# Final layer turned to samples on partitions, with a double-buffered output tile and strided output stores

A Trainium2 kernel in raw Bass, reviewed for correctness before it was run.

## The reference

~~~python
import numpy as np
import jax
import jax.numpy as jnp
def _softmax(x, axis=-1):
    return jax.nn.softmax(x, axis=axis)
def _gelu(x):
    return jax.nn.gelu(x, approximate=True)
def _silu(x):
    return jax.nn.silu(x)
def _sigmoid(x):
    return jax.nn.sigmoid(x)
def _layernorm(x, axis=-1, eps=1e-05):
    m = jnp.mean(x, axis=axis, keepdims=True)
    v = jnp.var(x, axis=axis, keepdims=True)
    return (x - m) / jnp.sqrt(v + eps)
def _scatter_add(tgt, idx, src, axis=0):
    return tgt.at[idx].add(src)
def _segment_sum(src, seg, n):
    return jax.ops.segment_sum(src, seg, n)
kernel_name = 'mk_dlrm_tower_d1_rec_r8_2e50d0'
def setup_inputs(seed: int=0):
    np.random.seed(seed)
    _w = jnp.asarray
    def _rec_inputs():
        import jax
        import jax.numpy as jnp
        _tk = jax.random.key(seed)
        dense_ctx = jax.random.normal(jax.random.fold_in(_tk, 190), (2048, 16), jnp.float32)
        ids = jnp.stack([jax.random.randint(jax.random.fold_in(_tk, 200 + f), (2048,), 0, v, jnp.int32) for f, v in enumerate([1250, 12500, 1000, 1000, 1250, 1250, 1000, 1000, 1000, 125000, 12500, 12500, 1000, 12500, 1250, 12500, 1000, 1250, 1250, 1000, 12500, 1250, 1000, 12500, 1000, 12500, 1000])], axis=1)
        tbl_0 = 0.05 * jax.random.normal(jax.random.fold_in(_tk, 500 + 0), (1250, 128), jnp.float32)
        tbl_1 = 0.05 * jax.random.normal(jax.random.fold_in(_tk, 500 + 1), (12500, 128), jnp.float32)
        tbl_2 = 0.05 * jax.random.normal(jax.random.fold_in(_tk, 500 + 2), (1000, 128), jnp.float32)
        tbl_3 = 0.05 * jax.random.normal(jax.random.fold_in(_tk, 500 + 3), (1000, 128), jnp.float32)
        tbl_4 = 0.05 * jax.random.normal(jax.random.fold_in(_tk, 500 + 4), (1250, 128), jnp.float32)
        tbl_5 = 0.05 * jax.random.normal(jax.random.fold_in(_tk, 500 + 5), (1250, 128), jnp.float32)
        tbl_6 = 0.05 * jax.random.normal(jax.random.fold_in(_tk, 500 + 6), (1000, 128), jnp.float32)
        tbl_7 = 0.05 * jax.random.normal(jax.random.fold_in(_tk, 500 + 7), (1000, 128), jnp.float32)
        tbl_8 = 0.05 * jax.random.normal(jax.random.fold_in(_tk, 500 + 8), (1000, 128), jnp.float32)
        tbl_9 = 0.05 * jax.random.normal(jax.random.fold_in(_tk, 500 + 9), (125000, 128), jnp.float32)
        tbl_10 = 0.05 * jax.random.normal(jax.random.fold_in(_tk, 500 + 10), (12500, 128), jnp.float32)
        tbl_11 = 0.05 * jax.random.normal(jax.random.fold_in(_tk, 500 + 11), (12500, 128), jnp.float32)
        tbl_12 = 0.05 * jax.random.normal(jax.random.fold_in(_tk, 500 + 12), (1000, 128), jnp.float32)
        tbl_13 = 0.05 * jax.random.normal(jax.random.fold_in(_tk, 500 + 13), (12500, 128), jnp.float32)
        tbl_14 = 0.05 * jax.random.normal(jax.random.fold_in(_tk, 500 + 14), (1250, 128), jnp.float32)
        tbl_15 = 0.05 * jax.random.normal(jax.random.fold_in(_tk, 500 + 15), (12500, 128), jnp.float32)
        tbl_16 = 0.05 * jax.random.normal(jax.random.fold_in(_tk, 500 + 16), (1000, 128), jnp.float32)
        tbl_17 = 0.05 * jax.random.normal(jax.random.fold_in(_tk, 500 + 17), (1250, 128), jnp.float32)
        tbl_18 = 0.05 * jax.random.normal(jax.random.fold_in(_tk, 500 + 18), (1250, 128), jnp.float32)
        tbl_19 = 0.05 * jax.random.normal(jax.random.fold_in(_tk, 500 + 19), (1000, 128), jnp.float32)
        tbl_20 = 0.05 * jax.random.normal(jax.random.fold_in(_tk, 500 + 20), (12500, 128), jnp.float32)
        tbl_21 = 0.05 * jax.random.normal(jax.random.fold_in(_tk, 500 + 21), (1250, 128), jnp.float32)
        tbl_22 = 0.05 * jax.random.normal(jax.random.fold_in(_tk, 500 + 22), (1000, 128), jnp.float32)
        tbl_23 = 0.05 * jax.random.normal(jax.random.fold_in(_tk, 500 + 23), (12500, 128), jnp.float32)
        tbl_24 = 0.05 * jax.random.normal(jax.random.fold_in(_tk, 500 + 24), (1000, 128), jnp.float32)
        tbl_25 = 0.05 * jax.random.normal(jax.random.fold_in(_tk, 500 + 25), (12500, 128), jnp.float32)
        tbl_26 = 0.05 * jax.random.normal(jax.random.fold_in(_tk, 500 + 26), (1000, 128), jnp.float32)
        _rk = jax.random.fold_in(_tk, 7)
        W_top1 = 0.0521996 * jax.random.normal(jax.random.fold_in(_tk, 801), (367, 512), jnp.float32)
        W_top2 = 0.0441942 * jax.random.normal(jax.random.fold_in(_tk, 802), (512, 256), jnp.float32)
        W_top3 = 0.0625 * jax.random.normal(jax.random.fold_in(_tk, 803), (256, 1), jnp.float32)
        b_top1 = jnp.zeros((512,), jnp.float32)
        b_top2 = jnp.zeros((256,), jnp.float32)
        return (dense_ctx, ids, tbl_0, tbl_1, tbl_2, tbl_3, tbl_4, tbl_5, tbl_6, tbl_7, tbl_8, tbl_9, tbl_10, tbl_11, tbl_12, tbl_13, tbl_14, tbl_15, tbl_16, tbl_17, tbl_18, tbl_19, tbl_20, tbl_21, tbl_22, tbl_23, tbl_24, tbl_25, tbl_26, W_top1, b_top1, W_top2, b_top2, W_top3)
    dense_ctx, ids, tbl_0, tbl_1, tbl_2, tbl_3, tbl_4, tbl_5, tbl_6, tbl_7, tbl_8, tbl_9, tbl_10, tbl_11, tbl_12, tbl_13, tbl_14, tbl_15, tbl_16, tbl_17, tbl_18, tbl_19, tbl_20, tbl_21, tbl_22, tbl_23, tbl_24, tbl_25, tbl_26, W_top1, b_top1, W_top2, b_top2, W_top3 = _rec_inputs()
    def _L0_rec_setup():
        import jax, jax.numpy as jnp
        import numpy as np
        def _tri_indices(num_feas):
            return np.array([i * num_feas + j for j in range(1, num_feas) for i in range(j)], dtype=np.int32)
        key = jax.random.key(seed)
        batch, num_feas, embed_dim = (2048, 27, 128)
        inputs = jax.random.normal(key, (batch, num_feas, embed_dim), dtype=jnp.float32)
        return {'inputs': inputs, 'num_feas': num_feas}
    _L0_rec_all = _L0_rec_setup()
    _L0_rec_in = {k: v for k, v in _L0_rec_all.items() if k in ()}
    del _L0_rec_all
    return {'dense_ctx': dense_ctx, 'ids': ids, 'tbl_0': tbl_0, 'tbl_1': tbl_1, 'tbl_2': tbl_2, 'tbl_3': tbl_3, 'tbl_4': tbl_4, 'tbl_5': tbl_5, 'tbl_6': tbl_6, 'tbl_7': tbl_7, 'tbl_8': tbl_8, 'tbl_9': tbl_9, 'tbl_10': tbl_10, 'tbl_11': tbl_11, 'tbl_12': tbl_12, 'tbl_13': tbl_13, 'tbl_14': tbl_14, 'tbl_15': tbl_15, 'tbl_16': tbl_16, 'tbl_17': tbl_17, 'tbl_18': tbl_18, 'tbl_19': tbl_19, 'tbl_20': tbl_20, 'tbl_21': tbl_21, 'tbl_22': tbl_22, 'tbl_23': tbl_23, 'tbl_24': tbl_24, 'tbl_25': tbl_25, 'tbl_26': tbl_26, 'W_top1': W_top1, 'b_top1': b_top1, 'W_top2': W_top2, 'b_top2': b_top2, 'W_top3': W_top3}
def reference(dense_ctx, ids, tbl_0, tbl_1, tbl_2, tbl_3, tbl_4, tbl_5, tbl_6, tbl_7, tbl_8, tbl_9, tbl_10, tbl_11, tbl_12, tbl_13, tbl_14, tbl_15, tbl_16, tbl_17, tbl_18, tbl_19, tbl_20, tbl_21, tbl_22, tbl_23, tbl_24, tbl_25, tbl_26, W_top1, b_top1, W_top2, b_top2, W_top3):
    import jax
    import jax.numpy as jnp
    def _L0_rec_ref(inputs, num_feas):
        import jax, jax.numpy as jnp
        import numpy as np
        def _tri_indices(num_feas):
            return np.array([i * num_feas + j for j in range(1, num_feas) for i in range(j)], dtype=np.int32)
        dot = jnp.einsum('bnd,bmd->bnm', inputs, inputs)
        idx = jnp.asarray(_tri_indices(num_feas))
        flat = dot.reshape(inputs.shape[0], num_feas * num_feas)
        return flat[:, idx]
    e = jnp.stack([tbl_0[ids[:, 0]], tbl_1[ids[:, 1]], tbl_2[ids[:, 2]], tbl_3[ids[:, 3]], tbl_4[ids[:, 4]], tbl_5[ids[:, 5]], tbl_6[ids[:, 6]], tbl_7[ids[:, 7]], tbl_8[ids[:, 8]], tbl_9[ids[:, 9]], tbl_10[ids[:, 10]], tbl_11[ids[:, 11]], tbl_12[ids[:, 12]], tbl_13[ids[:, 13]], tbl_14[ids[:, 14]], tbl_15[ids[:, 15]], tbl_16[ids[:, 16]], tbl_17[ids[:, 17]], tbl_18[ids[:, 18]], tbl_19[ids[:, 19]], tbl_20[ids[:, 20]], tbl_21[ids[:, 21]], tbl_22[ids[:, 22]], tbl_23[ids[:, 23]], tbl_24[ids[:, 24]], tbl_25[ids[:, 25]], tbl_26[ids[:, 26]]], axis=1)
    z = _L0_rec_ref(e, 27)
    z = z.reshape(z.shape[0], -1)
    h = jnp.concatenate([z, dense_ctx], axis=1)
    h = jnp.maximum(h @ W_top1 + b_top1, 0.0)
    h = jnp.maximum(h @ W_top2 + b_top2, 0.0)
    y = h @ W_top3
    return y
_drawn_inputs = setup_inputs
def setup_inputs(seed=0):
    import zlib
    import numpy as np
    out = dict(_drawn_inputs(seed))
    spreads = {'b_top1': (0.0, 0.1), 'b_top2': (0.0, 0.1)}
    factors = {}
    for name, (base, spread) in spreads.items():
        noise = np.random.default_rng([zlib.crc32(name.encode()), seed]).standard_normal(out[name].shape)
        drawn = base * np.exp(spread * noise) if base else spread * noise
        out[name] = jnp.asarray(drawn.astype(out[name].dtype))
    for name, factor in factors.items():
        out[name] = (out[name] * factor).astype(out[name].dtype)
    return out
~~~

## The kernel before

This version passed the check below.

~~~python
import concourse.bass as bass
from concourse import mybir
from contextlib import ExitStack
P = 128
BATCH, D = 2048, 128
FEATURES = 27
DENSE = 16
ONEHOT = [2, 3, 6, 7, 8, 12, 16, 19, 22, 24, 26]
GATHERED = [f for f in range(FEATURES) if f not in ONEHOT]
NG, NO = len(GATHERED), len(ONEHOT)
NO_FIRST = 7
LATE = ONEHOT[NO_FIRST:]
DMA_RING = 4096
BLK = 256
BLOCKS = BATCH // BLK
TILES = BLK // P
NT = BATCH // P
QUAD = 4
NQ = BLK // QUAD
PAD = P // QUAD
VOCAB = 1000
CHUNKS = 8
VP = VOCAB // CHUNKS
PART = 2
PARTS = CHUNKS // PART
MASK_RING = 3
IDB_RING = 4
GROUP = 4
NGR = NG // GROUP
NGR_FIRST = NGR + len(LATE) // GROUP
SLOTS = GATHERED + ONEHOT
SLOT = FEATURES + 1
RING = 5
def looked_up(b):
    return NO if b > 0 else NO_FIRST
def pairs(b):
    return (looked_up(b) + 1) // 2
def lookup(b, f):
    return f if b == 0 else NO_FIRST + NO * (b - 1) + f
def pair(b, v):
    return v if b == 0 else pairs(0) + pairs(1) * (b - 1) + v
def groups(t):
    return NGR if t >= TILES else NGR_FIRST
def group(t, g):
    return NGR_FIRST * min(t, TILES) + NGR * max(t - TILES, 0) + g
def group_slot(g):
    return GROUP * g if g < NGR else NG + NO_FIRST
UNIT_Q = 8
UNITS = NQ // UNIT_Q
UNITS_TILE = UNITS // TILES
H1, H2 = 512, 256
M1, M2 = H1 // P, H2 // P
MLP_STEPS = M1 + M2 + 1
MLP_FREED = M2 + 1
STRIDE = FEATURES + 1
KMAX = 13
I_CHUNKS = [(0, 9), (9, 18), (18, 26)]
DENSE_HALF = DENSE // 2
DENSE_AT = 9 * KMAX
FAR_AT = 8 * KMAX
BIAS_AT = FAR_AT + 13
K_ROWS = [DENSE_AT + DENSE_HALF, DENSE_AT + DENSE_HALF, BIAS_AT + 1]
PARTS_UNTIL = [6, 12, 18, 24, 29, 34, 39, NO * PARTS]
SPLIT_Z_AT, LAYER1_AT, SPLIT_H1_AT, LAYER2_AT, LAYER3_AT = 3, (3, 4, 5, 6), (5, 7), 7, 0
GROUPS_AT = {0: [0], 1: [1], 2: [2], 3: [3, 4]}
FIRST_GROUPS_AT = {1: 0, 2: 1, 3: 2, 5: 3, 6: 4}
def unit_parts(u):
    return [(k // PARTS, k % PARTS) for k in range(PARTS_UNTIL[u - 1] if u > 0 else 0, PARTS_UNTIL[u])]
def build(nc, ids_gather, ids_onehot, dense, tables, w1, b1, w2, b2, w3, y):
    f32, f32r, i32 = mybir.dt.float32, mybir.dt.float32r, mybir.dt.int32
    ALU = mybir.AluOpType
    ACT = mybir.ActivationFunctionType
    dots_dram = nc.dram_tensor("dots_dram", (BLOCKS, P, FEATURES * NQ), f32).ap()
    with ExitStack() as ctx:
        def sb(name, shape, dt):
            return ctx.enter_context(nc.sbuf_tensor(name, shape, dt))
        def pb(name, shape):
            return ctx.enter_context(nc.psum_tensor(name, shape, f32))
        def sem(name):
            return ctx.enter_context(nc.semaphore(name))
        tab_hi = sb("tab_hi", [P, NO, CHUNKS, D], f32r)
        tab_lo = sb("tab_lo", [P, NO, CHUNKS, D], f32r)
        emb = sb("emb", [P, 2, BLK * SLOT], f32)
        rows = sb("rows", [P, RING, GROUP, D], f32)
        idx = sb("idx", [P, group(NT, 0) * GROUP], i32)
        idb = sb("idb", [P, IDB_RING, BLK], i32)
        mask = sb("mask", [P, MASK_RING, PART, BLK], f32r)
        dots = sb("dots", [P, 2, FEATURES * NQ], f32)
        zT = sb("zT", [P, 3, BLK], f32)
        z_hi = sb("z_hi", [P, 3, BLK], f32r)
        z_lo = sb("z_lo", [P, 3, BLK], f32r)
        w1_hi = sb("w1_hi", [P, 3, H1], f32r)
        w1_lo = sb("w1_lo", [P, 3, H1], f32r)
        w2_hi = sb("w2_hi", [P, M1, H2], f32r)
        w2_lo = sb("w2_lo", [P, M1, H2], f32r)
        w3_sb = sb("w3_sb", [P, M2], f32)
        b2_sb = sb("b2_sb", [P, M2], f32)
        h1_hi = sb("h1_hi", [P, M1, BLK], f32r)
        h1_lo = sb("h1_lo", [P, M1, BLK], f32r)
        h2 = sb("h2", [P, M2, BLK], f32)
        ident = sb("ident", [P, P], f32)
        cmp_i = sb("cmp_i", [P, CHUNKS], i32)
        cmp = sb("cmp", [P, CHUNKS], f32)
        STAGES = 7
        staged = [emb[0:VP, 1, k * CHUNKS * D:(k + 1) * CHUNKS * D] for k in range(STAGES)]
        w1_staged = dots[:, 1, 0:3 * H1].rearrange("p (c n) -> p c n", c=3)
        w2_staged = [zT[:, c, :] for c in range(3)] + [h2[:, 0, :]]
        samples = [emb[:, k, :].rearrange("p (b s) -> p b s", s=SLOT) for k in range(2)]
        y_sb = h2[0:1, 0, :]
        tile_ps = pb("tile_ps", [P, 2, 512])
        onehot_ps = pb("onehot_ps", [P, 2, 512])
        dots_ps = pb("dots_ps", [P, 2, 512])
        mlp_ps = pb("mlp_ps", [P, 2, 512])
        idx_in = sem("idx_in")
        table_in = [sem(f"table_in{f}") for f in range(NO)]
        idb_in = [sem(f"idb_in{k}") for k in range(IDB_RING)]
        w1_in = sem("w1_in")
        weights_in = sem("weights_in")
        gathered = [sem(f"gathered{k}") for k in range(RING)]
        ident_zeroed = sem("ident_zeroed")
        ident_ready = sem("ident_ready")
        cmp_iota = sem("cmp_iota")
        cmp_ready = sem("cmp_ready")
        hi_ready = sem("hi_ready")
        lo_ready = sem("lo_ready")
        dots_ps_zero = sem("dots_ps_zero")
        mask_ready = sem("mask_ready")
        mask_used = sem("mask_used")
        tile_ps_full = sem("tile_ps_full")
        tile_ps_empty = sem("tile_ps_empty")
        onehot_ps_empty = sem("onehot_ps_empty")
        dots_ps_full = sem("dots_ps_full")
        dots_ps_empty = sem("dots_ps_empty")
        mlp_ps_full = sem("mlp_ps_full")
        mlp_ps_empty = sem("mlp_ps_empty")
        dots_out = [sem(f"dots_out{k}") for k in range(2)]
        last_out = [sem(f"last_out{q}") for q in range(TILES)]
        z_in = [sem(f"z_in{c}") for c in range(3)]
        last_z_in = [sem(f"last_z_in{c}") for c in range(3)]
        dense_in = sem("dense_in")
        z_hi_ready = sem("z_hi_ready")
        z_split = sem("z_split")
        w1_hi_ready = sem("w1_hi_ready")
        w1_lo_ready = sem("w1_lo_ready")
        w2_hi_ready = sem("w2_hi_ready")
        w2_lo_ready = sem("w2_lo_ready")
        ones_ready = sem("ones_ready")
        h1_hi_ready = sem("h1_hi_ready")
        h1_split = sem("h1_split")
        y_out = sem("y_out")
        block = ctx.enter_context(nc.Block())
        LAST = BLOCKS - 1
        @block.sync
        def _(sp):
            def load_idb(b, f):
                n = lookup(b, f)
                if n >= IDB_RING:
                    sp.wait_ge(mask_ready, PARTS * (n - IDB_RING + 1))
                sp.dma_start(idb[:, n % IDB_RING, :],
                             ids_onehot[f:f + 1, b * BLK:(b + 1) * BLK].broadcast_to([P, BLK])
                             ).then_inc(idb_in[n % IDB_RING], 16)
            def load_table(f):
                if f >= STAGES:
                    sp.wait_ge(lo_ready, f - STAGES + 1)
                for a, z in ((0, 112), (112, VP)):
                    sp.dma_start(staged[f % STAGES][a:z, :],
                                 tables[ONEHOT[f]].rearrange("(p c) d -> p (c d)", c=CHUNKS)[a:z, :]
                                 ).then_inc(table_in[f], 16)
            def load_weights():
                row = 0
                for c, rows_in in enumerate(K_ROWS[:2] + [BIAS_AT]):
                    sp.dma_start(w1_staged[0:rows_in, c, :], w1[row:row + rows_in, :]).then_inc(w1_in, 16)
                    row += rows_in
                sp.dma_start(w1_staged[BIAS_AT:BIAS_AT + 1, 2, :], b1).then_inc(w1_in, 16)
                for c in range(M1):
                    sp.dma_start(w2_staged[c], w2[c * P:(c + 1) * P, :]).then_inc(weights_in, 16)
                sp.dma_start(w3_sb[:, :], w3).then_inc(weights_in, 16)
                sp.dma_start(b2_sb[:, :], b2).then_inc(weights_in, 16)
            def load_dense(b):
                if b == 0:
                    sp.wait_ge(ones_ready, 1)
                else:
                    sp.wait_ge(z_split, 3 * b)
                sp.dma_start(zT[DENSE_AT:DENSE_AT + DENSE_HALF, 0:2, :],
                             dense[:, b * BLK:(b + 1) * BLK].rearrange("(c p) x -> p c x", c=2)
                             ).then_inc(dense_in, 16)
            def store_dots(b, at, src, ng, landed):
                for s in range(QUAD):
                    dst = bass.AP(dots_dram.tensor, b * P * FEATURES * NQ + at + s * ng,
                                  [[FEATURES * QUAD * ng, PAD], [QUAD * ng, FEATURES], [1, ng]])
                    sp.dma_start(dst, src[PAD * s:PAD * (s + 1), :].rearrange("p (j g) -> p j g", g=ng)
                                 ).then_inc(landed, 16)
            def load_z(b, at, cols, ng, arrived):
                row, first = QUAD * ng, b * P * FEATURES * NQ + at
                for c, (a, z) in enumerate(I_CHUNKS):
                    src = bass.AP(dots_dram.tensor, first + (STRIDE * a + 1) * row,
                                  [[row, KMAX], [STRIDE * row, z - a], [1, row]])
                    sp.dma_start(zT[0:(z - a) * KMAX, c, cols], src).then_inc(arrived[c], 16)
                src = bass.AP(dots_dram.tensor, first + (KMAX + 1) * row, [[STRIDE * row, 13], [1, row]])
                sp.dma_start(zT[FAR_AT:FAR_AT + 13, 2, cols], src).then_inc(arrived[2], 16)
            def store_y(b):
                sp.wait_ge(mlp_ps_empty, MLP_FREED * (b + 1))
                sp.dma_start(y[0:1, b * BLK:(b + 1) * BLK], y_sb).then_inc(y_out, 16)
            sp.dma_start(idx[:, :], ids_gather).then_inc(idx_in, 16)
            for f in range(IDB_RING):
                load_idb(0, f)
                load_table(f)
            for f in range(IDB_RING, NO_FIRST):
                load_table(f)
                load_idb(0, f)
            for f in range(NO_FIRST, NO):
                load_table(f)
                load_idb(1, f - NO_FIRST)
            load_weights()
            for b in range(BLOCKS):
                if b > 0:
                    sp.wait_ge(dots_ps_empty, UNITS * b)
                    store_dots(b - 1, 0, dots[:, (b - 1) % 2, :], NQ, dots_out[(b - 1) % 2])
                if b < LAST:
                    load_idb(b + 1, 4)
                if b > 0:
                    load_dense(b - 1)
                    sp.wait_ge(dots_out[(b - 1) % 2], 16 * QUAD * ((b - 1) // 2 + 1))
                    load_z(b - 1, 0, slice(0, BLK), NQ, z_in)
                if b < LAST:
                    load_idb(b + 1, 5)
                if b >= 2:
                    store_y(b - 2)
                if b < LAST:
                    for f in range(6, NO):
                        load_idb(b + 1, f)
                if b + 2 < BLOCKS:
                    for f in range(IDB_RING):
                        load_idb(b + 2, f)
            half = FEATURES * NQ // TILES
            for q in range(TILES):
                sp.wait_ge(dots_ps_empty, UNITS * LAST + UNITS_TILE * (q + 1))
                store_dots(LAST, q * P * half, dots[:, LAST % 2, q * half:(q + 1) * half], NQ // TILES,
                           last_out[q])
            load_dense(LAST)
            for q in range(TILES):
                sp.wait_ge(last_out[q], 16 * QUAD)
                load_z(LAST, q * P * half, slice(q * P, (q + 1) * P), NQ // TILES,
                       z_in if q == 0 else last_z_in)
            store_y(LAST - 1)
            sp.wait_ge(y_out, 16 * LAST)
            store_y(LAST)
            sp.wait_ge(y_out, 16 * BLOCKS)
        @block.gpsimd
        def _(pool):
            nc.gpsimd.iota(cmp_i[:, :], pattern=[[1, CHUNKS]], base=0, channel_multiplier=CHUNKS
                           ).then_inc(cmp_iota, 1)
            nc.gpsimd.memset(ident[:, :], 0.0).then_inc(ident_zeroed, 1)
            pool.wait_ge(ident_zeroed, 1)
            nc.gpsimd.affine_select(out=ident[:, :], in_=ident[:, :], compare_op=ALU.not_equal, fill=1.0,
                                    base=0, pattern=[[-1, P]], channel_multiplier=1).then_inc(ident_ready, 1)
            pool.wait_ge(ident_ready, 1)
            pool.wait_ge(idx_in, 16)
            for t in range(NT):
                for g in range(groups(t)):
                    n = group(t, g)
                    if n >= RING:
                        pool.wait_ge(tile_ps_full, n - RING + 1)
                    for i in range(GROUP):
                        feature, at = SLOTS[group_slot(g) + i], GROUP * n + i
                        nc.gpsimd.indirect_dma_start(
                            rows[:, n % RING, i, :], None, tables[feature][:, :],
                            bass.IndirectOffsetOnAxis(idx[:, at:at + 1], 0)
                            ).then_inc(gathered[n % RING], 16)
        @block.scalar
        def _(act):
            def split_hi(f):
                act.wait_ge(table_in[f], 32)
                nc.scalar.copy(tab_hi[0:VP, f, :, :].rearrange("p c d -> p (c d)"), staged[f % STAGES]
                               ).then_inc(hi_ready, 1)
            def empty_onehot(b, v):
                a, z = 2 * v, min(2 * v + 2, looked_up(b))
                act.wait_ge(mask_used, PARTS * lookup(b, z))
                nc.scalar.copy(samples[b % 2][:, :, NG + a:NG + z],
                               onehot_ps[:, pair(b, v) % 2, 0:(z - a) * BLK].rearrange(
                                   "p (k b) -> p b k", k=z - a)
                               ).then_inc(onehot_ps_empty, 1)
            def empty_group(t, g):
                b, q, at = t // TILES, t % TILES, group_slot(g)
                n = group(t, g)
                act.wait_ge(tile_ps_full, n + 1)
                nc.scalar.copy(samples[b % 2][:, q * P:(q + 1) * P, at:at + GROUP],
                               tile_ps[:, n % 2, :].rearrange("p (k b) -> p b k", k=GROUP)
                               ).then_inc(tile_ps_empty, 1)
            def empty_dots(b, u):
                act.wait_ge(dots_ps_full, UNITS * b + u + 1)
                if u == 0 and b == 1:
                    act.wait_ge(w1_lo_ready, 1)
                if u == 0 and b >= 2:
                    act.wait_ge(dots_out[b % 2], 16 * QUAD * (b // 2))
                if b < LAST:
                    dst = dots[:, b % 2, :].rearrange("p (j g) -> p j g", g=NQ)
                    at = u * UNIT_Q
                else:
                    q = u // UNITS_TILE
                    dst = dots[:, b % 2, :].rearrange("p (q j g) -> p q j g", q=TILES, j=FEATURES)[:, q]
                    at = u % UNITS_TILE * UNIT_Q
                nc.scalar.copy(dst[:, :, at:at + UNIT_Q],
                               dots_ps[:, u % 2, 0:UNIT_Q * FEATURES].rearrange("p (c j) -> p j c", c=UNIT_Q)
                               ).then_inc(dots_ps_empty, 1)
            def relu1(b, k):
                act.wait_ge(mlp_ps_full, MLP_STEPS * b + 2 * k + 2)
                nc.scalar.activation(h1_hi[:, 2 * k:2 * k + 2, :].rearrange("p m b -> p (m b)"),
                                     mlp_ps[:, k, :], ACT.Relu).then_inc(h1_hi_ready, 1)
            def relu2(b):
                if b > 0:
                    act.wait_ge(y_out, 16 * b)
                for m in range(M2):
                    act.wait_ge(mlp_ps_full, MLP_STEPS * b + M1 + m + 1)
                    nc.scalar.activation(h2[:, m, :], mlp_ps[:, m, 0:BLK], ACT.Relu, bias=b2_sb[:, m:m + 1]
                                         ).then_inc(mlp_ps_empty, 1)
            def empty_y(b):
                act.wait_ge(mlp_ps_full, MLP_STEPS * (b + 1))
                if b < LAST:
                    dst = y_sb.rearrange("p (g s) -> p g s", s=QUAD)
                    src = mlp_ps[0:1, 0, 0:BLK].rearrange("p (s g) -> p g s", s=QUAD)
                else:
                    dst = y_sb.rearrange("p (q g s) -> p q g s", q=TILES, s=QUAD)
                    src = mlp_ps[0:1, 0, 0:BLK].rearrange("p (q s g) -> p q g s", q=TILES, s=QUAD)
                nc.scalar.copy(dst, src).then_inc(mlp_ps_empty, 1)
            def split_w1_hi():
                act.wait_ge(w1_in, 16 * 4)
                for c in range(3):
                    moved = nc.scalar.copy(w1_hi[0:K_ROWS[c], c, :], w1_staged[0:K_ROWS[c], c, :])
                moved.then_inc(w1_hi_ready, 1)
            def split_w2_hi():
                act.wait_ge(weights_in, 16 * (M1 + 2))
                for c in range(M1):
                    moved = nc.scalar.copy(w2_hi[:, c, :], w2_staged[c])
                moved.then_inc(w2_hi_ready, 1)
            split_hi(0)
            split_hi(1)
            for f in range(NO_FIRST):
                split_hi(f + 2)
                if f % 2 == 1 or f == NO_FIRST - 1:
                    empty_onehot(0, f // 2)
                if f in FIRST_GROUPS_AT:
                    empty_group(0, FIRST_GROUPS_AT[f])
            for f in range(NO_FIRST + 2, NO):
                split_hi(f)
            for b in range(BLOCKS):
                for u in range(UNITS):
                    t = TILES * b + u // UNITS_TILE + 1
                    for g in GROUPS_AT[u % UNITS_TILE]:
                        if t < NT and g < groups(t):
                            if t == TILES and g == 0:
                                act.wait_ge(lo_ready, NO)
                            empty_group(t, g)
                    empty_dots(b, u)
                    if b < LAST:
                        for f, h in unit_parts(u):
                            if h == PARTS - 1 and (f % 2 == 1 or f == NO - 1):
                                if b == 0 and f == 1:
                                    act.wait_ge(lo_ready, NO)
                                empty_onehot(b + 1, f // 2)
                    if b == 0 and u == 4:
                        split_w1_hi()
                    if b == 0 and u == 5:
                        split_w2_hi()
                    if b > 1 and u == LAYER3_AT:
                        empty_y(b - 2)
                    if 0 < b < LAST:
                        for k in range(M1 // 2):
                            if u == LAYER1_AT[2 * k + 1]:
                                relu1(b - 1, k)
                        if u == LAYER2_AT:
                            relu2(b - 1)
            for b in (LAST - 1, LAST):
                for k in range(M1 // 2):
                    relu1(b, k)
                relu2(b)
                empty_y(b)
        @block.vector
        def _(dve):
            def masks(b, f, h):
                k = lookup(b, f)
                if h == 0:
                    dve.wait_ge(idb_in[k % IDB_RING], 16 * (k // IDB_RING + 1))
                n = PARTS * k + h
                if n >= MASK_RING:
                    dve.wait_ge(mask_used, n - MASK_RING + 1)
                for c in range(PART):
                    at = h * PART + c
                    made = nc.vector.tensor_scalar(mask[0:VP, n % MASK_RING, c, :],
                                                   idb[0:VP, k % IDB_RING, :],
                                                   cmp[0:VP, at:at + 1], None, ALU.is_equal)
                made.then_inc(mask_ready, 1)
            def split_lo(f):
                dve.wait_ge(hi_ready, f + 1)
                nc.vector.tensor_tensor(
                    tab_lo[0:VP, f, :, :].rearrange("p c d -> p (c d)"), staged[f % STAGES],
                    tab_hi[0:VP, f, :, :].rearrange("p c d -> p (c d)").bitcast(f32),
                    ALU.subtract).then_inc(lo_ready, 1)
            def split_w1_lo():
                dve.wait_ge(w1_hi_ready, 1)
                for c in range(3):
                    made = nc.vector.tensor_tensor(w1_lo[0:K_ROWS[c], c, :], w1_staged[0:K_ROWS[c], c, :],
                                                   w1_hi[0:K_ROWS[c], c, :].bitcast(f32), ALU.subtract)
                made.then_inc(w1_lo_ready, 1)
            def split_w2_lo():
                dve.wait_ge(w2_hi_ready, 1)
                for c in range(M1):
                    made = nc.vector.tensor_tensor(w2_lo[:, c, :], w2_staged[c],
                                                   w2_hi[:, c, :].bitcast(f32), ALU.subtract)
                made.then_inc(w2_lo_ready, 1)
                dve.wait_ge(w2_lo_ready, 1)
                nc.vector.memset(zT[BIAS_AT // 32 * 32:P, 2, :], 1.0).then_inc(ones_ready, 1)
            def split_z(b, c):
                if c == 0:
                    dve.wait_ge(dense_in, 16 * (b + 1))
                dve.wait_ge(z_in[c], (32 if c == 2 else 16) * (b + 1))
                if b == LAST:
                    dve.wait_ge(last_z_in[c], 32 if c == 2 else 16)
                nc.vector.tensor_copy(z_hi[0:K_ROWS[c], c, :], zT[0:K_ROWS[c], c, :]
                                      ).then_inc(z_hi_ready, 1)
                dve.wait_ge(z_hi_ready, 3 * b + c + 1)
                nc.vector.tensor_tensor(z_lo[0:K_ROWS[c], c, :], zT[0:K_ROWS[c], c, :],
                                        z_hi[0:K_ROWS[c], c, :].bitcast(f32), ALU.subtract
                                        ).then_inc(z_split, 1)
            def split_h1(b, k):
                dve.wait_ge(h1_hi_ready, M1 // 2 * b + k + 1)
                lo, hi = [x[:, 2 * k:2 * k + 2, :].rearrange("p m b -> p (m b)") for x in (h1_lo, h1_hi)]
                nc.vector.scalar_tensor_tensor(lo, mlp_ps[:, k, :], 0.0, hi.bitcast(f32), ALU.max,
                                               ALU.subtract).then_inc(h1_split, 1)
            dve.wait_ge(cmp_iota, 1)
            nc.vector.tensor_copy(cmp[:, :], cmp_i[:, :]).then_inc(cmp_ready, 1)
            nc.vector.memset(dots_ps[:, :, :], 0.0).then_inc(dots_ps_zero, 1)
            dve.wait_ge(cmp_ready, 1)
            for f in range(NO_FIRST):
                for h in range(PARTS):
                    if f == 0 and h == PARTS - 1:
                        split_lo(0)
                    if h == PARTS - 1:
                        split_lo(f + 1)
                    masks(0, f, h)
            for b in range(BLOCKS):
                for u in range(UNITS):
                    if b < LAST:
                        for i, (f, h) in enumerate(unit_parts(u)):
                            masks(b + 1, f, h)
                            if b == 0 and h == PARTS - 1 and NO_FIRST + 1 + f < NO:
                                split_lo(NO_FIRST + 1 + f)
                            if b > 0 and u == SPLIT_Z_AT and i % 2 == 1:
                                split_z(b - 1, i // 2)
                            if b > 0 and i == 1 and u in SPLIT_H1_AT:
                                split_h1(b - 1, SPLIT_H1_AT.index(u))
                    if b == 0 and u == 4:
                        split_w1_lo()
                    if b == 0 and u == 5:
                        split_w2_lo()
            for b in (LAST - 1, LAST):
                for c in range(3):
                    split_z(b, c)
                for k in range(M1 // 2):
                    split_h1(b, k)
        @block.tensor
        def _(pe):
            def onehot(b, f, h):
                n = pair(b, f // 2)
                if f % 2 == 0 and h == 0 and n >= 2:
                    pe.wait_ge(onehot_ps_empty, n - 1)
                if b == 0 and h == 0:
                    pe.wait_ge(lo_ready, f + 1)
                if b == 1 and h == 0 and f >= NO_FIRST:
                    pe.wait_ge(lo_ready, f + 1)
                out = onehot_ps[:, n % 2, f % 2 * BLK:(f % 2 + 1) * BLK]
                k = PARTS * lookup(b, f) + h
                pe.wait_ge(mask_ready, k + 1)
                for c in range(PART):
                    at = h * PART + c
                    nc.tensor.matmul(out, tab_hi[0:VP, f, at, :], mask[0:VP, k % MASK_RING, c, :],
                                     start=(at == 0), stop=False)
                    done = nc.tensor.matmul(out, tab_lo[0:VP, f, at, :], mask[0:VP, k % MASK_RING, c, :],
                                            start=False, stop=(at == CHUNKS - 1))
                done.then_inc(mask_used, 1)
            def tile_group(t, g):
                n = group(t, g)
                if n >= 2:
                    pe.wait_ge(tile_ps_empty, n - 1)
                pe.wait_ge(gathered[n % RING], 16 * GROUP * (n // RING + 1))
                for i in range(GROUP):
                    done = nc.tensor.transpose(tile_ps[:, n % 2, i * P:(i + 1) * P], rows[:, n % RING, i, :],
                                               ident[:, :])
                done.then_inc(tile_ps_full, 1)
            def dot_unit(b, u):
                n = UNITS * b + u
                if n >= 2:
                    pe.wait_ge(dots_ps_empty, n - 1)
                if u % UNITS_TILE == 0:
                    pe.wait_ge(tile_ps_empty, group(TILES * b + u // UNITS_TILE + 1, 0))
                    pe.wait_ge(onehot_ps_empty, pair(b + 1, 0))
                for i in range(UNIT_Q):
                    for s in range(QUAD):
                        sample = samples[b % 2][:, (u * UNIT_Q + i) * QUAD + s, 0:FEATURES]
                        done = nc.tensor.matmul(
                            dots_ps[PAD * s:PAD * s + FEATURES, u % 2, i * FEATURES:(i + 1) * FEATURES],
                            sample, sample, start=True, stop=True)
                done.then_inc(dots_ps_full, 1)
            def product(out, w_hi, w_lo, x_hi, x_lo, first, last):
                nc.tensor.matmul(out, w_hi, x_hi, start=first, stop=False)
                nc.tensor.matmul(out, w_lo, x_hi, start=False, stop=False)
                return nc.tensor.matmul(out, w_hi, x_lo, start=False, stop=last)
            def layer1(b, m):
                if m == 0 and b > 0:
                    pe.wait_ge(mlp_ps_empty, MLP_FREED * b)
                if m == 0 and b == 0:
                    pe.wait_ge(w1_lo_ready, 1)
                for c in range(3):
                    if m == 0:
                        pe.wait_ge(z_split, 3 * b + c + 1)
                    k, cols = K_ROWS[c], slice(m * P, (m + 1) * P)
                    done = product(mlp_ps[:, m // 2, m % 2 * BLK:(m % 2 + 1) * BLK],
                                   w1_hi[0:k, c, cols], w1_lo[0:k, c, cols],
                                   z_hi[0:k, c, :], z_lo[0:k, c, :], c == 0, c == 2)
                done.then_inc(mlp_ps_full, 1)
            def layer2(b):
                if b == 0:
                    pe.wait_ge(w2_lo_ready, 1)
                for m in range(M2):
                    for c in range(M1):
                        if m == 0 and c % 2 == 0:
                            pe.wait_ge(h1_split, M1 // 2 * b + c // 2 + 1)
                        cols = slice(m * P, (m + 1) * P)
                        done = product(mlp_ps[:, m, 0:BLK], w2_hi[:, c, cols], w2_lo[:, c, cols],
                                       h1_hi[:, c, :], h1_lo[:, c, :], c == 0, c == M1 - 1)
                    done.then_inc(mlp_ps_full, 1)
            def layer3(b):
                if b == 0:
                    pe.wait_ge(weights_in, 16 * (M1 + 2))
                for c in range(M2):
                    pe.wait_ge(mlp_ps_empty, MLP_FREED * b + c + 1)
                    done = nc.tensor.matmul(mlp_ps[0:1, 0, 0:BLK], w3_sb[:, c:c + 1], h2[:, c, :],
                                            start=(c == 0), stop=(c == M2 - 1))
                done.then_inc(mlp_ps_full, 1)
            pe.wait_ge(ident_ready, 1)
            for f in range(NO_FIRST):
                for h in range(PARTS):
                    onehot(0, f, h)
                if f in FIRST_GROUPS_AT:
                    tile_group(0, FIRST_GROUPS_AT[f])
            pe.wait_ge(dots_ps_zero, 1)
            for b in range(BLOCKS):
                for u in range(UNITS):
                    t = TILES * b + u // UNITS_TILE + 1
                    for g in GROUPS_AT[u % UNITS_TILE]:
                        if t < NT and g < groups(t):
                            tile_group(t, g)
                    dot_unit(b, u)
                    if b < LAST:
                        for f, h in unit_parts(u):
                            onehot(b + 1, f, h)
                    if b > 1 and u == LAYER3_AT:
                        layer3(b - 2)
                    if 0 < b < LAST:
                        if u in LAYER1_AT:
                            layer1(b - 1, LAYER1_AT.index(u))
                        if u == LAYER2_AT:
                            layer2(b - 1)
            for b in (LAST - 1, LAST):
                for m in range(M1):
                    layer1(b, m)
                layer2(b)
                layer3(b)
def pair_column(a, c):
    i, j = min(a, c), max(a, c)
    return j * (j - 1) // 2 + i
def layer1_rows():
    pairs = FEATURES * (FEATURES - 1) // 2
    def pair(row):
        return pair_column(SLOTS[row // FEATURES], SLOTS[row % FEATURES])
    order = []
    for c, (a, z) in enumerate(I_CHUNKS):
        order += [pair(STRIDE * i + k) for k in range(1, KMAX + 1) for i in range(a, z)]
        if c < 2:
            order += [pairs + c * DENSE_HALF + i for i in range(DENSE_HALF)]
    order += [pair(STRIDE * i + KMAX + 1) for i in range(13)]
    return order
def kernel(**inputs):
    import numpy as _np
    import concourse.bacc as _bacc
    from concourse import mybir as _mybir
    from concourse.bass_utils import run_bass_kernel_spmd as _run
    nc = _bacc.Bacc("TRN2", target_bir_lowering=False, num_devices=1,
                    dynamic_dma_scratch_size=DMA_RING)
    ids = _np.asarray(inputs["ids"])
    dense = _np.asarray(inputs["dense_ctx"])
    split = (BLOCKS - 1) * BLK
    arrays = {
        "ids_gather": _np.stack([ids[t * P:(t + 1) * P, SLOTS[group_slot(g) + i]] for t in range(NT)
                                 for g in range(groups(t)) for i in range(GROUP)], axis=1),
        "ids_onehot": ids[:, ONEHOT].T,
        "dense": _np.concatenate([
            dense[:split].reshape(BLOCKS - 1, NQ, QUAD, DENSE).transpose(3, 0, 2, 1).reshape(DENSE, -1),
            dense[split:].reshape(TILES, NQ // TILES, QUAD, DENSE).transpose(3, 0, 2, 1).reshape(DENSE, -1),
        ], axis=1),
        "w1": _np.asarray(inputs["W_top1"])[layer1_rows(), :],
        "b1": _np.asarray(inputs["b_top1"]).reshape(1, H1),
        "w2": _np.asarray(inputs["W_top2"]),
        "b2": _np.asarray(inputs["b_top2"]).reshape(M2, P).T,
        "w3": _np.asarray(inputs["W_top3"]).reshape(M2, P).T,
    }
    for f in range(FEATURES):
        arrays[f"tbl_{f}"] = _np.asarray(inputs[f"tbl_{f}"])
    arrays = {k: _np.ascontiguousarray(v) for k, v in arrays.items()}
    aps = {k: nc.dram_tensor(k, v.shape, _mybir.dt.from_np(v.dtype), kind="ExternalInput").ap()
           for k, v in arrays.items()}
    y = nc.dram_tensor("y", (1, BATCH), _mybir.dt.float32, kind="ExternalOutput").ap()
    build(nc, aps["ids_gather"], aps["ids_onehot"], aps["dense"], [aps[f"tbl_{f}"] for f in range(FEATURES)],
          aps["w1"], aps["b1"], aps["w2"], aps["b2"], aps["w3"], y)
    r = _run(nc, [arrays], core_ids=[0])
    return r.results[0]["y"].reshape(BATCH, 1)
~~~

## The change

The last matmul now takes the `h2` activations as the stationary operand and the `w3` column as a one-column moving operand, so 256 results land as two columns over 128 partitions instead of one long row on one partition. ScalarE then drains a [128, 2] block instead of 256 elements of a single lane. A small `y_sb` with two slots replaces the row borrowed from `h2`, so `relu2` no longer waits for the previous output store. The sample permutation moves from the ScalarE copy into the DRAM access pattern of two stores per block.

~~~diff
--- before.py
+++ after.py
@@ -97,17 +97,17 @@
         b2_sb = sb("b2_sb", [P, M2], f32)
         h1_hi = sb("h1_hi", [P, M1, BLK], f32r)
         h1_lo = sb("h1_lo", [P, M1, BLK], f32r)
         h2 = sb("h2", [P, M2, BLK], f32)
+        y_sb = sb("y_sb", [P, 2, TILES], f32)
         ident = sb("ident", [P, P], f32)
         cmp_i = sb("cmp_i", [P, CHUNKS], i32)
         cmp = sb("cmp", [P, CHUNKS], f32)
         STAGES = 7
         staged = [emb[0:VP, 1, k * CHUNKS * D:(k + 1) * CHUNKS * D] for k in range(STAGES)]
         w1_staged = dots[:, 1, 0:3 * H1].rearrange("p (c n) -> p c n", c=3)
         w2_staged = [zT[:, c, :] for c in range(3)] + [h2[:, 0, :]]
         samples = [emb[:, k, :].rearrange("p (b s) -> p b s", s=SLOT) for k in range(2)]
-        y_sb = h2[0:1, 0, :]
         tile_ps = pb("tile_ps", [P, 2, 512])
         onehot_ps = pb("onehot_ps", [P, 2, 512])
         dots_ps = pb("dots_ps", [P, 2, 512])
         mlp_ps = pb("mlp_ps", [P, 2, 512])
@@ -199,9 +199,15 @@
                 src = bass.AP(dots_dram.tensor, first + (KMAX + 1) * row, [[STRIDE * row, 13], [1, row]])
                 sp.dma_start(zT[FAR_AT:FAR_AT + 13, 2, cols], src).then_inc(arrived[2], 16)
             def store_y(b):
                 sp.wait_ge(mlp_ps_empty, MLP_FREED * (b + 1))
-                sp.dma_start(y[0:1, b * BLK:(b + 1) * BLK], y_sb).then_inc(y_out, 16)
+                for q in range(TILES):
+                    if b < LAST:
+                        at, into = b * BLK + QUAD // TILES * q, [[1, QUAD // TILES], [QUAD, NQ], [1, 1]]
+                    else:
+                        at, into = b * BLK + P * q, [[1, QUAD], [QUAD, NQ // TILES], [1, 1]]
+                    sp.dma_start(bass.AP(y.tensor, at, into), y_sb[:, b % 2, q:q + 1],
+                                 allow_slow_non_contiguous=True).then_inc(y_out, 16)
             sp.dma_start(idx[:, :], ids_gather).then_inc(idx_in, 16)
             for f in range(IDB_RING):
                 load_idb(0, f)
                 load_table(f)
@@ -242,11 +248,10 @@
                 sp.wait_ge(last_out[q], 16 * QUAD)
                 load_z(LAST, q * P * half, slice(q * P, (q + 1) * P), NQ // TILES,
                        z_in if q == 0 else last_z_in)
             store_y(LAST - 1)
-            sp.wait_ge(y_out, 16 * LAST)
             store_y(LAST)
-            sp.wait_ge(y_out, 16 * BLOCKS)
+            sp.wait_ge(y_out, 16 * TILES * BLOCKS)
         @block.gpsimd
         def _(pool):
             nc.gpsimd.iota(cmp_i[:, :], pattern=[[1, CHUNKS]], base=0, channel_multiplier=CHUNKS
                            ).then_inc(cmp_iota, 1)
@@ -307,23 +312,17 @@
                 act.wait_ge(mlp_ps_full, MLP_STEPS * b + 2 * k + 2)
                 nc.scalar.activation(h1_hi[:, 2 * k:2 * k + 2, :].rearrange("p m b -> p (m b)"),
                                      mlp_ps[:, k, :], ACT.Relu).then_inc(h1_hi_ready, 1)
             def relu2(b):
-                if b > 0:
-                    act.wait_ge(y_out, 16 * b)
                 for m in range(M2):
                     act.wait_ge(mlp_ps_full, MLP_STEPS * b + M1 + m + 1)
                     nc.scalar.activation(h2[:, m, :], mlp_ps[:, m, 0:BLK], ACT.Relu, bias=b2_sb[:, m:m + 1]
                                          ).then_inc(mlp_ps_empty, 1)
             def empty_y(b):
                 act.wait_ge(mlp_ps_full, MLP_STEPS * (b + 1))
-                if b < LAST:
-                    dst = y_sb.rearrange("p (g s) -> p g s", s=QUAD)
-                    src = mlp_ps[0:1, 0, 0:BLK].rearrange("p (s g) -> p g s", s=QUAD)
-                else:
-                    dst = y_sb.rearrange("p (q g s) -> p q g s", q=TILES, s=QUAD)
-                    src = mlp_ps[0:1, 0, 0:BLK].rearrange("p (q s g) -> p q g s", q=TILES, s=QUAD)
-                nc.scalar.copy(dst, src).then_inc(mlp_ps_empty, 1)
+                if b >= 2:
+                    act.wait_ge(y_out, 16 * TILES * (b - 1))
+                nc.scalar.copy(y_sb[:, b % 2, :], mlp_ps[:, 0, 0:TILES]).then_inc(mlp_ps_empty, 1)
             def split_w1_hi():
                 act.wait_ge(w1_in, 16 * 4)
                 for c in range(3):
                     moved = nc.scalar.copy(w1_hi[0:K_ROWS[c], c, :], w1_staged[0:K_ROWS[c], c, :])
@@ -531,12 +530,13 @@
                     done.then_inc(mlp_ps_full, 1)
             def layer3(b):
                 if b == 0:
                     pe.wait_ge(weights_in, 16 * (M1 + 2))
-                for c in range(M2):
-                    pe.wait_ge(mlp_ps_empty, MLP_FREED * b + c + 1)
-                    done = nc.tensor.matmul(mlp_ps[0:1, 0, 0:BLK], w3_sb[:, c:c + 1], h2[:, c, :],
-                                            start=(c == 0), stop=(c == M2 - 1))
+                for q in range(TILES):
+                    for c in range(M2):
+                        pe.wait_ge(mlp_ps_empty, MLP_FREED * b + c + 1)
+                        done = nc.tensor.matmul(mlp_ps[:, 0, q:q + 1], h2[:, c, q * P:(q + 1) * P],
+                                                w3_sb[:, c:c + 1], start=(c == 0), stop=(c == M2 - 1))
                 done.then_inc(mlp_ps_full, 1)
             pe.wait_ge(ident_ready, 1)
             for f in range(NO_FIRST):
                 for h in range(PARTS):
~~~

## The check

The check is the build for the chip, then a run in the instruction-level simulator with its race detector on. The run must end, and the outputs must be finite and agree with the reference within bounds. The ways it can end:

A. it passes
B. a data race: two accesses to the same memory (SBUF, PSUM or DRAM) that nothing orders, a PSUM bank conflict among them
C. a semaphore race: a wait that different increments can meet, or an increment or clear that is not ordered with a wait and can change what the wait sees
D. deadlock or hang: instructions wait on each other for ever, whether the build finds the cycle, the simulator stops, or the run times out
E. NaN or inf turns up in an output or on the way
F. wrong values: finite, but they differ from the reference by more than the check allows
G. a read of memory that was never written or still holds another tile's data, or an access out of bounds
H. the build refuses the kernel: no space, an operand or instruction that the hardware rules do not allow, or a check of the builder such as low-precision accumulation
I. the chip stops the program with an error

## The review, before the run

**`y_out` and `y_sb` (least trusted).** `empty_y(b)` writes slot `b % 2`, which the stores of block b-2 read. The guard written for this is `act.wait_ge(y_out, 16 * TILES * (b - 1))`.

- Each `store_y` issues two DMAs of +16 each. Blocks 0..b-2 therefore contribute exactly 32(b-1), so the arithmetic is right if only those stores can have counted.
- `store_y(b-1)` is gated only by `mlp_ps_empty >= 3b`, which `empty_y(b-1)` satisfies. That comes before `empty_y(b)` on ScalarE, so the store may already be in flight at the wait.
- First case, b = 2: the wait is `y_out >= 32`. SP issues `store_y(0)` in loop trip 2 and `store_y(1)` in trip 3. ScalarE reaches the wait in trip 4 at u = 0. Four +16 increments are then eligible, and nothing orders the first pair's completion before the second pair.
- On SP, the waits between the two stores are on `dots_ps_empty`, `z_split`, `dots_out`, `mask_ready` and `mlp_ps_empty`. None is on `y_out`. No ScalarE wait on `y_out` comes earlier either, because `empty_y(0)` and `empty_y(1)` skip it.
- Sharing the SP queue does not help. The Trainium skill's DMA page says completion is not FIFO per issuing engine, and that two in-flight DMAs sharing a semaphore can satisfy the earlier one's count early.

The old code was safe. `relu2(b)` waited for `16 * b`, that is every store issued so far, before `store_y(b)` could be enabled. The other DMA semaphores keep this discipline: `dots_out` and `idb_in` are split per slot, and `z_in` and `dense_in` are gated through `z_split`. Here one semaphore serves two slots. In a timed run the old store probably landed long before, but the ordering is not established. One semaphore per slot would close it.

**`h2` reuse: safe.** `relu2(b+1)` waits for `mlp_ps_full >= 7(b+1)+5`. `layer3(b)` increments to 7(b+1) earlier in PE order. The removed `y_out` wait protected only the old alias.

**`mlp_ps`: safe.** At q = 0, c = 0, PE waits for 3b+1, so bank 0 has been drained while `relu2` may still read bank 1. The q = 1 waits are already met. `empty_y` reads after 7(b+1), and the next `layer1` waits for 3(b+1).

**Accumulation: safe.** The two q groups run one after the other. The second `start` clears written-bits but keeps column 0's data, as the skill's PSUM page states. `layer1` already packs two groups per bank this way.

**Layout: safe.**
- For b < 7, partition p of tile q is column 128q+p. Its sample is 4(p%64) + 2q + p//64, which matches offset `2*q` with `[[1,2],[4,64]]`.
- For the last block, the column is 128q+32s+g and the sample is 128q+4g+s, which matches `[[1,4],[4,32]]`.
- The two stores hit disjoint DRAM elements.

**Operands: likely fine.** The [128,128] stationary and [128,1] moving operands are both fp32, and the output is 128 partitions by one column. The DMA sides have 128 elements each in different shapes, as `load_z` already does. `allow_slow_non_contiguous=True` is not used elsewhere in the kernel, so a small build risk remains.

**Space: safe.** `y_sb` adds 16 bytes per partition. The total is about 223.4 KB against 225.3 KB after the 4 KB DMA ring.

**Deadlock: none found.** `empty_y(6)` needs 160, from stores 0..4. `empty_y(7)` needs 192, from stores 0..5. All of these are issued by SP trip 7 without depending on those copies. The final wait of 256 equals 8 × 32.

**Uninitialised reads and numerics: safe.** All 128 rows of both `y_sb` columns are written before each store, and the products stay fp32.

Chances: A 0.19, B 0.07, C 0.64, D 0.01, E 0.01, F 0.02, G 0.01, H 0.04, I 0.01.

Forecast: C.

## The result

The version failed with a semaphore race.

~~~text
SemaphoreRace: Activation (I-1516) waits for semaphore $159 y_out >= 32, which can be met by SP (I-180) (incremented it to 16), SP (I-181) (incremented it to 32) and also by SP (I-217) (incremented it to 48), SP (I-218) (incremented it to 64): on hardware the wait may pass after either.
~~~

## The repair

A later version passed the same check. Against the failing version:

~~~diff
--- before.py
+++ after.py
@@ -98,7 +98,7 @@
         h1_hi = sb("h1_hi", [P, M1, BLK], f32r)
         h1_lo = sb("h1_lo", [P, M1, BLK], f32r)
         h2 = sb("h2", [P, M2, BLK], f32)
-        y_sb = sb("y_sb", [P, 2, TILES], f32)
+        y_sb = sb("y_sb", [P, BLOCKS, TILES], f32)
         ident = sb("ident", [P, P], f32)
         cmp_i = sb("cmp_i", [P, CHUNKS], i32)
         cmp = sb("cmp", [P, CHUNKS], f32)
@@ -205,7 +205,7 @@
                         at, into = b * BLK + QUAD // TILES * q, [[1, QUAD // TILES], [QUAD, NQ], [1, 1]]
                     else:
                         at, into = b * BLK + P * q, [[1, QUAD], [QUAD, NQ // TILES], [1, 1]]
-                    sp.dma_start(bass.AP(y.tensor, at, into), y_sb[:, b % 2, q:q + 1],
+                    sp.dma_start(bass.AP(y.tensor, at, into), y_sb[:, b, q:q + 1],
                                  allow_slow_non_contiguous=True).then_inc(y_out, 16)
             sp.dma_start(idx[:, :], ids_gather).then_inc(idx_in, 16)
             for f in range(IDB_RING):
@@ -319,9 +319,7 @@
                                          ).then_inc(mlp_ps_empty, 1)
             def empty_y(b):
                 act.wait_ge(mlp_ps_full, MLP_STEPS * (b + 1))
-                if b >= 2:
-                    act.wait_ge(y_out, 16 * TILES * (b - 1))
-                nc.scalar.copy(y_sb[:, b % 2, :], mlp_ps[:, 0, 0:TILES]).then_inc(mlp_ps_empty, 1)
+                nc.scalar.copy(y_sb[:, b, :], mlp_ps[:, 0, 0:TILES]).then_inc(mlp_ps_empty, 1)
             def split_w1_hi():
                 act.wait_ge(w1_in, 16 * 4)
                 for c in range(3):
~~~

## Which parts matter

Each of these was run through the same check:

- only the part of the repair at lines 101 to 101 (from `y_sb = sb("y_sb", [P, 2, TILES], f32)`) of the failing version: failed with a semaphore race, as before
- only the part of the repair at lines 208 to 208 (from `sp.dma_start(bass.AP(y.tensor, at, into), y_sb[:, b % 2, q:q + 1],`) of the failing version: was refused by the build ("IndexError: index 2 for dimension 1 is out of range [0, 2) for [128, 2, 2]. Note bass does not support negative indexing. /   line 613, in kernel: build(nc, aps["ids_gather"], aps["ids_onehot"], aps["dense"], [aps[f"tbl_{f}"] for f in range(FEATURES)], /   line 153, in build: @block.sync")
- only the part of the repair at lines 322 to 324 (from `if b >= 2:`) of the failing version: was refused by the build ("IndexError: index 2 for dimension 1 is out of range [0, 2) for [128, 2, 2]. Note bass does not support negative indexing. /   line 611, in kernel: build(nc, aps["ids_gather"], aps["ids_onehot"], aps["dense"], [aps[f"tbl_{f}"] for f in range(FEATURES)], /   line 275, in build: @block.scalar")
- the repair without its part at lines 101 to 101 (from `y_sb = sb("y_sb", [P, 2, TILES], f32)`) of the failing version: was refused by the build ("IndexError: index 2 for dimension 1 is out of range [0, 2) for [128, 2, 2]. Note bass does not support negative indexing. /   line 611, in kernel: build(nc, aps["ids_gather"], aps["ids_onehot"], aps["dense"], [aps[f"tbl_{f}"] for f in range(FEATURES)], /   line 153, in build: @block.sync")
- the repair without its part at lines 208 to 208 (from `sp.dma_start(bass.AP(y.tensor, at, into), y_sb[:, b % 2, q:q + 1],`) of the failing version: gave wrong values ("output 0 (2048, 1): relative error 7.663e-01 (under 2e-2 is asked for); farthest at (1687, 0): -0.1681279093027115 for 0.2288929522037506")
- the repair without its part at lines 322 to 324 (from `if b >= 2:`) of the failing version: failed with a semaphore race, as before

## Why

**The fault.** Two lines meet badly. `store_y` issues `TILES` = 2 DMAs per block, each ending in `.then_inc(y_out, 16)`. `empty_y` protects the two-slot `y_sb` with `if b >= 2:` and `act.wait_ge(y_out, 16 * TILES * (b - 1))`. One semaphore counts the stores of both slots, while the wait means one particular pair of them.

**The arithmetic.** The threshold 32 occurs only for b = 2, so I-1516 is the wait of `empty_y(2)`. It should cover `store_y(0)`, which read slot 0. `y_out` is incremented only in `store_y`, 32 per call, in block order. I-180 and I-181 (to 16 and 32) are therefore the two DMAs of `store_y(0)`. I-217 and I-218 (to 48 and 64) are those of `store_y(1)`.

**The order of events.**
- SP calls `store_y(b - 2)` in trip b, so `store_y(0)` falls in trip 2 and `store_y(1)` in trip 3.
- `store_y(1)` waits for `mlp_ps_empty` ≥ 6, which the copy of `empty_y(1)` supplies. ScalarE does that in trip 3 at u = 0.
- ScalarE reaches `empty_y(2)` only in trip 4 at u = 0. By then `store_y(1)` may already be in flight.
- No `y_out` wait lies between the two stores on SP, and `empty_y(0)` and `empty_y(1)` skip theirs.

Four increments of 16 can thus meet a wait for 32, which is what the tool reports. The waits for b ≥ 3 have the same form; only the first is reported.

The version before was sound. `relu2(b)` waited for `16 * b`, the total of all stores issued so far. `store_y(b)` could not be issued until later in ScalarE's order.

**The repair.** `y_sb` gets `BLOCKS` slots, `store_y` and `empty_y` index it with `b`, and the wait is deleted. Each slot is written by one copy and each of its columns is read by one store, after `sp.wait_ge(mlp_ps_empty, MLP_FREED * (b + 1))`. There is no reuse left to guard. The one remaining `y_out` wait asks for 16 × 2 × 8 = 256, which is every increment. This is a cure, since the hazard behind the wait is gone too. The cost is 64 bytes per partition instead of 16.

**What the part runs decide.**
- The larger tile alone keeps the wait, and the race stays.
- The repair without its lines 322 to 324 keeps the wait, and the race stays.
- The repair without line 208 gave wrong values and no semaphore race. The worst row, 1687, lies in block 6. Its store read slot 6 % 2 = 0, which holds block 0's results.
- The index changes without the larger tile are refused with an `IndexError`.

Deleting the wait removes the message. With the tile and both indices that deletion leaves no reuse to guard, and the repair without any one of its three parts failed.

The new `layer3` operand order, the strided stores and `allow_slow_non_contiguous=True` do not cause the fault by themselves, for the repaired version keeps them and passes.

**Not settled.** Keeping two slots with one semaphore each, and a wait of `16 * TILES * (b // 2)`, should also close it; not run. Deleting the wait while keeping two slots was not run either. The message does not show that any slot was really overwritten early.

## On a chip

Harm would need both stores in flight at the wait: the Trainium skill's page "DMA: Bandwidth & Descriptors" says a count shared by two DMAs in flight can be filled by the later one, and ScalarE would then overwrite slot 0 while `store_y(0)` still reads it. In this kernel it is ruled out: before `store_y(1)`, SP waits for the full `dots_out` count of stores issued after `store_y(0)` on the same queue over all 16 engines, and by that page an earlier descriptor has finished reading when a later one completes. Nothing shown measures it on a chip.

## The review in hindsight

The forecast C was right, and the cause was the place the review trusted least. The deciding step was to go beyond the total, where "the arithmetic is right if only those stores can have counted", and ask which other increments could already be in flight at the wait. Placing `store_y(0)`, `store_y(1)` and `empty_y(2)` in trips 2, 3 and 4 gave "Four +16 increments are then eligible", which is the tool's message with the same threshold of 32.

Comparing it with the old `relu2` wait, which covered every store issued so far, showed what the change had lost. The proposed fix, one semaphore per slot, differs from the repair that passed and was not run.

One point could have been taken further. The review lists `dots_out` among SP's waits and says the old store probably landed long before, but "nothing orders the first pair's completion before the second pair" does not weigh that SP waits in trip 3 for the full `dots_out` count of stores issued after `store_y(0)`. The checker reports the `y_out` wait all the same, so the forecast was unaffected, but the `dots_out` wait bears on whether harm is possible on a chip.

## What to carry to other kernels

When a buffer goes from one slot to several, look again at every DMA semaphore that guards it. A wait for fewer increments than may already be in flight can be met by the wrong DMA, even when the running total is correct. Options are to let the wait cover everything that can have been issued so far, to give each slot its own semaphore, or, where the buffer is small, to give each trip its own slot and drop the wait. For the first two, check that no increment beyond those counted can meet the wait in their place; for the third, check that no slot is used twice and that the kernel still waits for its last stores. When dropping the wait, change the size, the writer's index and the reader's index together.
